# A change to a kernel

A Trainium2 kernel in raw Bass for eight cores. Each change is traced through the code before it is run; then its result is given, and at the end why.

## The inputs

From the reference program:

~~~python
kernel_name = 'mk_cond_resid_d2_seqx_r8_9a8d7d'
~~~

The reference program's inputs, by name, type and shape, before any split over the cores:

~~~text
x: float32 [128, 32, 256]
itok_Bx257_0_4111: int32 [128, 257]
itok_B_37_3939: int32 [128]
itok_B_0_7: int32 [128]
fside_8xS_0: float32 [8, 32]
L0_cond_Wq: float32 [256, 256]
L0_cond_Wk: float32 [128, 256]
L0_cond_Wv: float32 [128, 256]
L0_cond_Wo: float32 [256, 256]
L0_cond_q_norm_scale: float32 [32]
L0_cond_k_norm_scale: float32 [32]
L0_cond_k_blocks: float32 [4112, 4, 16, 32]
L0_cond_v_blocks: float32 [4112, 4, 16, 32]
L1_cond_weights: float32 [8, 32, 32]
~~~

## The kernel

This version passes the check below. Parts that the changes do not touch are left out, as marked.

~~~python
from contextlib import ExitStack
import concourse.bass as bass
from concourse import mybir
ALU = mybir.AluOpType
ACT = mybir.ActivationFunctionType
AX = mybir.AxisListType.X
F32 = mybir.dt.float32
BF16 = mybir.dt.bfloat16
I32 = mybir.dt.int32
P = 128
NCORES = 8
B, T, D = 128, 32, 256
OB = B // NCORES
G, M, HD = 4, 2, 32
HALF = HD // 2
GH = G * HD
ROW = 2 * GH
BLOCK, NBLK = 16, 257
CBLK = 16 * NBLK
CROWS = CBLK * BLOCK
WINDOW = 128
BT = P // T
QUADS = OB // BT
WIN = 160
REST = WIN - P
TILES = QUADS * (BT + 1)
# ... lines 27 to 30 left out
NROWS = NEW_FIRST + B * T // RUN * RUN_STEP
# ... lines 32 to 35 left out
NW = 3
JW = WINDOW // BLOCK + NW
NSUB = 8
EB = 8
NE = EB * JW
NH = OB // EB
SCALE = float(D) ** -0.5
EPS = 1e-6
BIG = 2.0 ** 100
SB = 32
CELLS = 64
BANK = 512
NTOK = B * T
# ... lines 49 to 55 left out
KV_USES = [("v", 0), ("v", 2), ("v", 4), ("v", 5), ("v", 6), ("v", 7), ("v", 8), ("v", 9), ("o", 0), ("o", 1), ("o", 2), ("o", 3)]
WEIGH_USES = [("v", 1), ("v", 3)]
def offsets(columns):
    at, n = {}, 0
    for name, width in columns:
# ... lines 61 to 70 stand in the diff
def attention_kernel(nc, ints, first, table, table_own, orders, aux, late, weights, xT, xown, rows, out):
    with ExitStack() as ctx:
        def sb(name, shape, dt=F32):
            return ctx.enter_context(nc.sbuf_tensor(name, shape, dt))
        def sem(name):
            return ctx.enter_context(nc.semaphore(name))
        def ps(name, cols):
            return ctx.enter_context(nc.psum_tensor(name, [P, cols], F32))
        xt_ps, pt_ps, o_ps, kv_ps = (ps(n, BANK) for n in ("xt_ps", "pt_ps", "o_ps", "kv_ps"))
        s_ps = ps("s_ps", 4 * BANK)
        def score_bank(i):
            return s_ps[:, i * BANK:(i + 1) * BANK]
        ids_ps, eid_ps, lost_ps, found_ps = score_bank(0), score_bank(1), o_ps, pt_ps
        q_ps, qT_ps = (score_bank(2), score_bank(3)), (pt_ps, score_bank(2))
        sub_ps, bias_ps = score_bank(0), score_bank(1)
        def kv_bank(p):
            return o_ps if ("v", p) in WEIGH_USES else kv_ps
        fst, lat = sb("fst", [P, NFIRST]), sb("lat", [P, NLATE])
        ints_sb = sb("ints_sb", [P, NINT], I32)
        tab = sb("tab", [P, NBLK], I32)
        tab_own = sb("tab_own", [P, NH, NBLK], I32)
        order_raw = sb("order_raw", [P, NORDER])
        wts, aux_sb = sb("wts", [P, NWEIGHT]), sb("aux_sb", [P, NAUX])
        scales = {w: sb(f"scale_{w}", [P, HD]) for w in "qk"}
        scales_s = {w: sb(f"scale_s_{w}", [P, HD]) for w in "qk"}
        xq = sb("xq", [P, QUADS, 2, P])
        x_res = sb("x_res", [P, QUADS, D])
        NSL = IO["subj"][0]
        slot_i, rest_i = sb("slot_i", [P, NSL], I32), sb("rest_i", [P, NSL], I32)
        slot, rest = sb("slot", [P, NSL]), sb("rest", [P, NSL])
        near = sb("near", [P, QUADS + OB])
# ... lines 102 to 108 stand in the diff
        mix = sb("mix", [P, OB, P])
        bias_own, bias = sb("bias_own", [P, QUADS, BT]), sb("bias", [P, QUADS])
        cover = sb("cover", [P, NW, BLOCK], BF16)
# ... lines 112 to 121 stand in the diff
        place = sb("place", [OB, BLOCK], I32)
        main_idx, main_slot = sb("main_idx", [P, SB], I32), sb("main_slot", [P, SB], I32)
        rest_cells = sb("rest_cells", [P, 2, SB], I32)
        rest_rows = sb("rest_rows", [P, 2, QUADS], I32)
        is_new, is_old, phase_new = sb("is_new", [P, TILES], I32), sb("is_old", [P, TILES], I32), sb("phase_new", [P, TILES])
        NT = TILES + QUADS
# ... lines 128 to 130 left out
        cc, ss = ({w: sb(f"{name}_{w}", [P, n, HD]) for w, n in (("k", TILES), ("q", QUADS))} for name in ("cc", "ss"))
        q_raw, q_sq, q_a, q_b, q_rot = (sb(n, [P, QUADS, M * GH]) for n in ("q_raw", "q_sq", "q_a", "q_b", "q_rot"))
        q_sum, q_rin = sb("q_sum", [P, QUADS * M * G]), sb("q_rin", [P, QUADS * M * G])
        qT = sb("qT", [P, QUADS, BT, M, T])
        xgT = [sb(f"xgT{i}", [P, 2, 2, P]) for i in range(2)]
        kv = sb("kv", [P, TILES, ROW])
        k_sq = sb("k_sq", [P, 2, GT, GH])
        k_a, k_b = sb("k_a", [P, GT, GH]), sb("k_b", [P, GT, GH])
        k_sum, k_rin = sb("k_sum", [P, 2, GT * G]), sb("k_rin", [P, 2, GT * G])
        kT = sb("kT", [P, QUADS, BT * WIN])
        start_a, low, last = sb("start_a", [P, QUADS]), sb("low", [P, QUADS]), sb("last", [P, QUADS])
        kept, upper = sb("kept", [P, QUADS, BLOCK]), sb("upper", [P, QUADS, REST])
        mask = sb("mask", [P, QUADS, WIN], BF16)
# ... lines 144 to 150 left out
        oT = [sb(f"oT{i}", [P, M, BT, T]) for i in range(2)]
        ob = sb("ob", [P, QUADS, D])
        def fc(name):
            return fst[:, FO[name][0]:FO[name][1]]
        def lc(name):
            return lat[:, LO[name][0]:LO[name][1]]
        wq = wts[:, WO["wq"][0]:WO["wq"][1]].rearrange("p (c n) -> p c n", c=2)
        wkv = wts[:, WO["wkv"][0]:WO["wkv"][1]].rearrange("p (c n) -> p c n", c=2)
# ... lines 159 to 165 stand in the diff
        rest_tok = rest[:, IO["tok"][0]:IO["tok"][1]]
        ints_in, fst_in, tab_in, own_in, order_in, aux_in, lat_in = (
            sem(n) for n in ("ints_in", "fst_in", "tab_in", "own_in", "order_in", "aux_in", "lat_in"))
        xq_in, wts_in, res_in = (sem(n) for n in ("xq_in", "wts_in", "res_in"))
        row_in = [sem(f"row_in{i}") for i in range(TILES)]
        out_done = sem("out_done")
# ... lines 172 to 180 stand in the diff
        sub_rdy, sub_done, mix_rdy, bias_rdy, mixed_done = (
            sem(n) for n in ("sub_rdy", "sub_done", "mix_rdy", "bias_rdy", "mixed_done"))
        q_proj, q_evac, q_sum_done, q_rin_done, q_halves, q_done, qt_ps_done, qt_done = (
            sem(n) for n in ("q_proj", "q_evac", "q_sum_done", "q_rin_done", "q_halves", "q_done", "qt_ps_done", "qt_done"))
        xt_done, kt_done, x_evac, k_evac, proj_done, sq_done, kv_evac, sum_done, halves_done, k_rin_done, rope_done = (
            sem(n) for n in ("xt_done", "kt_done", "x_evac", "k_evac", "proj_done", "sq_done", "kv_evac", "sum_done", "halves_done", "k_rin_done", "rope_done"))
        masked, half_done, s_done, min_done, exp_done, share_done, pt_done, pt_evac, pv_done = (
            sem(n) for n in ("masked", "half_done", "s_done", "min_done", "exp_done", "share_done", "pt_done", "pt_evac", "pv_done"))
        rest_turned, rest_evac, rest_done, o_evac, wo_done, ob_done = (
            sem(n) for n in ("rest_turned", "rest_evac", "rest_done", "o_evac", "wo_done", "ob_done"))
# ... lines 191 to 197 left out
        PARTS = [(k, slice(0, D), kv_ps) for k in range(QUADS - 1)]
        PARTS += [(QUADS - 1, slice(0, D // 2), kv_ps), (QUADS - 1, slice(D // 2, D), xt_ps)]
# ... lines 200 to 204 left out
            k, cols, _ = PARTS[n]
            engine.wait_ge(ob_done, n + 1)
            engine.dma_start(out[k * P:(k + 1) * P, cols], ob[:, k, cols]).then_inc(out_done, 16)
        @block.sync
# ... lines 209 to 217 stand in the diff
            for n in range(len(PARTS) - 1):
                store(sp, n)
            sp.wait_ge(out_done, 16 * len(PARTS))
        @block.gpsimd
        def _(pool):
            n_chain = [0]
            def link(ins):
# ... lines 225 to 244 stand in the diff
            pool.tensor_tensor(names[:, :, 2, :], wslot[:, :].rearrange("p (w o) -> p w o", o=1).broadcast_to([P, NW, BLOCK]),
                               cover[:, :, :], ALU.mult).then_inc(names_rdy, 1)
            def subject(c):
                pool.tensor_scalar(bias_of[:, c, :], chosen[:, c, :], ac("bias")[:, c:c + 1], None, ALU.mult)
                ins = pool.tensor_tensor(sub_of[:, c, :, :], sub_one[:, c, :].rearrange("p (b t) -> p b t", b=1).broadcast_to([P, OB, T]),
                                         chosen[:, c, :].rearrange("p (b o) -> p b o", o=1).broadcast_to([P, OB, T]), ALU.mult)
                ins.then_inc(sub_rdy, 1)
            pool.wait_ge(near_rdy, 1)
            for c in range(2):
                pool.tensor_scalar(chosen[:, c, :], subj_f, fc("scol")[:, c:c + 1], None, ALU.is_equal)
# ... lines 255 to 265 stand in the diff
                if i % 2 == 0 and i >= 8:
                    pool.wait_ge(x_evac, i // 2 - 3)
                pool.indirect_dma_start(kv[:, i, :], None, rows, bass.IndirectOffsetOnAxis(ap=idx, axis=0),
                                        bounds_check=NROWS - 1, oob_is_err=False).then_inc(row_in[i], 16)
# ... lines 270 to 273 left out
            for k in range(0, QUADS, 2):
                quarter_rows(k)
                pool.wait_ge(rest_rdy, BT)
                for n in (k, k + 1):
                    gather_rows(REST_TILE[n], rest_rows[:, 0, n:n + 1])
                quarter_rows(k + 1)
# ... lines 280 to 287 stand in the diff
                act.wait_ge(ang_rdy, 1)
                A(sin[:, :, :], red[:, :, :], ACT.Sin)
                A(cos[:, :, :], cosarg[:, :, :], ACT.Sin, bias=fc("halfpi")).then_inc(sin_done, 1)
            def queries(h):
                act.wait_ge(q_proj, h + 1)
                t = slice(2 * h, 2 * h + 2)
                A(q_raw[:, t, :].rearrange("p t n -> p (t n)"), q_ps[h], ACT.Copy)
                A(q_sq[:, t, :].rearrange("p t n -> p (t n)"), q_ps[h], ACT.Square, scale=HD ** -0.5).then_inc(q_evac, 1)
# ... lines 296 to 302 stand in the diff
                act.wait_ge(sub_done, 1)
                act.wait_ge(mix_zeroed, 1)
                for r in range(BT):
                    part = slice(r * T, (r + 1) * T)
                    ins = A(mix[part, :, r * T:(r + 1) * T], sub_ps[part, :].rearrange("p (b t) -> p b t", b=OB), ACT.Copy)
                ins.then_inc(mix_rdy, 1)
            def evac_x(p):
# ... lines 310 to 312 left out
                A(xgT[p % 2][:, :, :, :].rearrange("p t c q -> p (t c q)"), xt_ps[:, :], ACT.Copy).then_inc(x_evac, 1)
            def squares(p):
# ... lines 315 to 319 left out
                A(k_sq[:, g % 2, at:at + 2, :], kv_bank(p)[:, :].rearrange("p (t n) -> p t n", t=2)[:, :, 0:GH], ACT.Square,
                  scale=HD ** -0.5).then_inc(sq_done, 1)
            def inverse_roots(sums, roots, done):
                A(roots, sums, ACT.Ln, bias=fc("eps")).then_inc(act_chain, 1)
                n_act[0] += 1
                act.wait_ge(act_chain, n_act[0])
                A(roots, roots, ACT.Exp, scale=-0.5).then_inc(done, 1)
# ... lines 327 to 333 left out
            def evac_q():
                for k in range(QUADS):
                    act.wait_ge(qt_ps_done, k // 2 + 1)
                    A(qT[:, k, :, :, :].rearrange("p j m t -> p m j t"),
                      qT_ps[k // 2][:, k % 2 * M * P:(k % 2 + 1) * M * P].rearrange("p (m j t) -> p m j t", m=M, j=BT), ACT.Copy,
                      scale=-SCALE).then_inc(qt_done, 1)
            def evac_k(g):
                act.wait_ge(kt_done, g + 1)
                t0, t1 = GROUPS[g]
                if t1 - t0 == BT:
                    k = MAIN_TILE.index(t0)
                    ins = A(kT[:, k, :].rearrange("p (j n) -> p j n", n=WIN)[:, :, 0:P], xt_ps[:, :].rearrange("p (j n) -> p j n", n=P), ACT.Copy)
                else:
                    k = REST_TILE.index(t0)
                    ins = A(kT[:, k:k + 2, :].rearrange("p k (j n) -> p k j n", n=WIN)[:, :, :, P:WIN],
                            xt_ps[:, 0:2 * P].rearrange("p (k j n) -> p k j n", k=2, n=REST), ACT.Copy)
                ins.then_inc(k_evac, 1)
            def exps(b):
# ... lines 352 to 355 left out
                for m in range(M):
                    ins = A(prob[k % 2][:, m, j * WIN:(j + 1) * WIN], score_bank(b % 4)[:, m * WIN:(m + 1) * WIN], ACT.Exp,
                            bias=nmax[b // 2 % 2][:, b % 2, m:m + 1], scale=-1.0, accum_out=rsum[k % 2][:, j, m:m + 1])
                ins.then_inc(exp_done, 1)
            def evac_p(b):
# ... lines 361 to 363 left out
                A(pT[b % 2][:, :, :].rearrange("p m q -> p (m q)"), pt_ps[:, 0:M * P], ACT.Copy).then_inc(pt_evac, 1)
            def evac_rest(k):
# ... lines 366 to 370 left out
                for j in range(BT):
                    part = slice(j * REST, (j + 1) * REST)
                    ins = A(pT_rest[part, j, :, :].rearrange("p m q -> p (m q)"), pt_ps[part, M * P:2 * M * P], ACT.Copy)
                ins.then_inc(rest_evac, 1)
            def evac_o(k):
                act.wait_ge(rest_done, k + 1)
                if k >= 2:
                    act.wait_ge(wo_done, k - 1)
# ... lines 379 to 386 stand in the diff
            sines()
            masks()
            squares(0)
            evac_x(1)
# ... lines 391 to 463 left out
            store(act, QUADS)
        @block.vector
        def _(dve):
            n_chain = [0]
            def link(ins):
                n_chain[0] += 1
# ... lines 470 to 476 stand in the diff
                link(V.tensor_tensor(a, pos[:, :].rearrange("p (t o) -> p t o", o=1).broadcast_to(shape),
                                     fc("inv").rearrange("p (o d) -> p o d", o=1).broadcast_to(shape), ALU.mult))
                link(V.tensor_scalar(n_turns, a, INV2PI, MAGIC, ALU.mult, ALU.add))
                link(V.tensor_scalar(n_turns, n_turns, MAGIC, None, ALU.subtract))
                for c in TWO_PI:
                    link(V.scalar_tensor_tensor(r, n_turns, -c, a if c == TWO_PI[0] else r, ALU.mult, ALU.add))
# ... lines 483 to 488 stand in the diff
            V.tensor_copy(slot[:, :], slot_i[:, :])
# ... lines 490 to 521 stand in the diff
                ins = V.scalar_tensor_tensor(
# ... lines 523 to 533 stand in the diff
                ins = V.scalar_tensor_tensor(
                    value[:, w, :, :], lost_ps[:, w * BLOCK:(w + 1) * BLOCK].rearrange("p (a o) -> p a o", a=1).broadcast_to([P, 3, BLOCK]),
                    0.0, names[:, w, :, :], ALU.is_equal, ALU.mult)
            ins.then_inc(value_rdy, 1)
# ... lines 538 to 543 stand in the diff
            dve.wait_ge(found_done, 1)
            dve.wait_ge(pool_zeroed, 2)
            def plane(a):
                return found_ps[:, a * CELLS:(a + 1) * CELLS]
            V.tensor_copy(new_row[:, :], plane(0))
            link(V.tensor_copy(cells[:, 1, :], plane(2)))
            link(V.tensor_tensor(new_row[:, :], new_row[:, :], plane(1), ALU.add))
            link(V.tensor_tensor(cells[:, 0, :], new_row[:, :], old_row[:, :], ALU.max))
            link(V.copy_predicated(cells[0:OB, :, 0:BLOCK], place[:, :].rearrange("p (a o) -> p a o", a=1).broadcast_to([OB, 2, BLOCK]),
                                   cells[0:OB, :, 2 * BLOCK:3 * BLOCK]))
# ... lines 554 to 556 left out
            link(ins)
# ... lines 558 to 560 left out
            link(V.transpose(main_slot[:, :], cells[:, 1, 0:SB]))
# ... lines 562 to 573 left out
            V.tensor_scalar(new_0, idx_0, float(NEW_FIRST), None, ALU.is_ge)
            V.tensor_scalar(new_1, idx_1, float(NEW_FIRST), None, ALU.is_ge)
            link(V.tensor_scalar(new_r, of_rest(rest_rows[:, 0, :]), float(NEW_FIRST), None, ALU.is_ge))
            V.tensor_scalar(pos[:, TILES:NT], tok_p, fc("tcol"), None, ALU.add)
            link(V.tensor_scalar(phase_new[:, :], is_new[:, :], fc("phase"), None, ALU.mult))
            V.tensor_scalar(is_old[:, :], is_new[:, :], 0, None, ALU.is_equal)
# ... lines 580 to 582 left out
            V.scalar_tensor_tensor(pos_0, slot_0, float(BLOCK), ph_0, ALU.mult, ALU.add)
            V.scalar_tensor_tensor(pos_1, slot_1, float(BLOCK), ph_1, ALU.mult, ALU.add)
            link(V.scalar_tensor_tensor(pos_r, of_rest(rest_rows[:, 1, :]), float(BLOCK), ph_r, ALU.mult, ALU.add))
            angles()
            def query_sums():
                dve.wait_ge(q_evac, 2)
                V.tensor_reduce(q_sum[:, :], q_sq[:, :, :].rearrange("p t (h d) -> p (t h) d", d=HD), AX, ALU.add).then_inc(q_sum_done, 1)
            def bounds():
                V.tensor_scalar(start_a[:, :], rest_tok, fc("tcol"), float(T - 1), ALU.add, ALU.subtract)
                link(V.tensor_scalar(low[:, :], tok_p, -1.0, float(WINDOW - 1), ALU.mult, ALU.add))
                link(V.scalar_tensor_tensor(low[:, :], low[:, :], fc("tcol"), rest_tok, ALU.max, ALU.add))
                V.tensor_scalar(low[:, :], low[:, :], 1.0, BIG, ALU.add, ALU.mult).then_inc(low_rdy, 1)
# ... lines 595 to 601 stand in the diff
            def kept_mask():
                dve.wait_ge(mask_rdy, QUADS + 1)
                V.tensor_tensor(mask[:, :, 0:BLOCK], mask[:, :, 0:BLOCK], kept[:, :, :], ALU.mult).then_inc(mask_kept, 1)
            def own_bias():
                dve.wait_ge(sub_done, 1)
                link(V.tensor_tensor(bias_own[:, :, :], bias_ps[:, 0:OB].rearrange("p (k j) -> p k j", j=BT),
                                     fc("own").rearrange("p (k j) -> p k j", k=1).broadcast_to([P, QUADS, BT]), ALU.mult))
                V.tensor_reduce(bias[:, :], bias_own[:, :, :], AX, ALU.add).then_inc(bias_rdy, 1)
            def scale_tables():
                dve.wait_ge(lat_in, 16)
                for w in "qk":
                    ins = V.tensor_scalar(scales[w][:, :], lc("scale_" + w), 1.0, None, ALU.add)
                link(ins)
                for w in "qk":
                    V.tensor_scalar(scales_s[w][:, 0:HALF], scales[w][:, HALF:HD], -1.0, None, ALU.mult)
                    ins = V.tensor_copy(scales_s[w][:, HALF:HD], scales[w][:, 0:HALF])
                link(ins)
            def tables(w, first, n):
                for dest, src, sc in ((cc[w], cos, scales[w]), (ss[w], sin, scales_s[w])):
                    ins = V.tensor_tensor(dest[:, :, :].rearrange("p t (h d) -> p t h d", h=2),
                                          src[:, first:first + n, :].rearrange("p t (h d) -> p t h d", h=1).broadcast_to([P, n, 2, HALF]),
                                          sc[:, :].rearrange("p (t h d) -> p t h d", t=1, h=2).broadcast_to([P, n, 2, HALF]), ALU.mult)
                return ins
            def rope_tables():
                dve.wait_ge(sin_done, 1)
                tables("q", TILES, QUADS)
                link(tables("k", 0, TILES))
                link(V.copy_predicated(cc["k"][:, :, :], is_old[:, :].rearrange("p (t o) -> p t o", o=1).broadcast_to([P, TILES, HD]),
                                       ones[:, 0:HD].rearrange("p (t d) -> p t d", t=1).broadcast_to([P, TILES, HD])))
# ... lines 631 to 638 left out
            def query_halves():
                halves(q_b[:, :, :], q_raw[:, :, :], ss["q"], M * G, QUADS)
                V.tensor_tensor(
                    q_a[:, :, :].rearrange("p t (h d) -> p t h d", d=HD), q_raw[:, :, :].rearrange("p t (h d) -> p t h d", d=HD),
                    cc["q"][:, :, :].rearrange("p t (o d) -> p t o d", o=1).broadcast_to([P, QUADS, M * G, HD]), ALU.mult).then_inc(q_halves, 1)
# ... lines 644 to 655 left out
            def group_halves(g):
# ... lines 657 to 659 left out
                V.tensor_reduce(k_sum[:, k, 0:n * G], k_sq[:, k, 0:n, :].rearrange("p t (h d) -> p (t h) d", d=HD), AX, ALU.add).then_inc(sum_done, 1)
# ... lines 661 to 695 left out
            def result(n):
# ... lines 697 to 699 left out
                V.tensor_scalar(ob[:, k, cols], projected(n), bias[:, k:k + 1], None, ALU.add).then_inc(ob_done, 1)
# ... lines 701 to 760 left out
        def _(pe):
            mm, tr = nc.tensor.matmul, nc.tensor.transpose
            def queries(h):
                for t in (2 * h, 2 * h + 1):
                    for ch in range(2):
                        ins = mm(q_ps[h][:, (t % 2) * 256:(t % 2 + 1) * 256], xq[:, t, ch, :], wq[:, ch, :], start=(ch == 0), stop=(ch == 1))
# ... lines 767 to 775 left out
                    what, n = uses[at - 1]
                    pe.wait_ge(kv_evac if what == "v" else ob_done, n + 1)
            def turn_x(p):
                free_turn(("x", p))
# ... lines 780 to 786 stand in the diff
                free_bank(WEIGH_USES if ("v", p) in WEIGH_USES else KV_USES, ("v", p))
                for t in range(2):
                    for ch in range(2):
                        ins = mm(kv_bank(p)[:, t * ROW:(t + 1) * ROW], xgT[p % 2][:, t, ch, :], wkv[:, ch, :], start=(ch == 0), stop=(ch == 1))
                ins.then_inc(proj_done, 1)
            def turn_k(g):
# ... lines 793 to 806 stand in the diff
                pe.wait_ge(old_rdy, 1)
                for c in range(2):
                    mm(sub_ps, ac("same"), sub_of[:, c, :, :].rearrange("p b t -> p (b t)"), start=(c == 0), stop=(c == 1))
                for c in range(2):
                    ins = mm(bias_ps[:, 0:OB], ac("same"), bias_of[:, c, :], start=(c == 0), stop=(c == 1))
                ins.then_inc(sub_done, 1)
            def mix_x(n):
                k, cols, bank = PARTS[n]
# ... lines 815 to 817 left out
                if bank is xt_ps:
# ... lines 819 to 821 left out
                for j in range(BT):
                    part = slice(j * T, (j + 1) * T)
                    ins = mm(projected(n)[part, :], mix[part, BT * k + j, part], x_res[part, k, cols], start=True, stop=False)
                ins.then_inc(mixed_done, 1)
            def masks(u):
# ... lines 827 to 831 left out
                elif u == 1:
                    pe.wait_ge(q_evac, 2)
                    pe.wait_ge(qt_done, QUADS)
                else:
                    pe.wait_ge(exp_done, 2 * u - 2)
                for b in (2 * u, 2 * u + 1):
                    k, j = batch_of(b)
                    mm(score_bank(b % 4)[:, 0:M * WIN], one_hot[:, j, :], mask[:, k, :].rearrange("p (m s) -> p m s", m=1).broadcast_to([P, M, WIN]),
# ... lines 840 to 848 left out
            def first_scores(u):
                pe.wait_ge(k_evac, keys_of(u // 2))
                if u == 0:
                    pe.wait_ge(qt_done, QUADS)
# ... lines 853 to 858 left out
            def turn_p(b):
# ... lines 860 to 867 left out
                for m in range(M):
                    ins = mm(pt_ps[:, m * P:(m + 1) * P], prob[k % 2][:, m, j * WIN:j * WIN + P], share[:, b % (2 * BT), m, :], start=True, stop=True)
                ins.then_inc(pt_done, 1)
            def turn_rest(k):
                pe.wait_ge(pt_evac, BT * (k + 1))
                for m in range(M):
                    for j in range(BT):
                        ins = mm(pt_ps[j * REST:(j + 1) * REST, (M + m) * P:(M + m + 1) * P], prob[k % 2][:, m, j * WIN + P:(j + 1) * WIN],
                                 share[:, (BT * k + j) % (2 * BT), m, :], start=True, stop=True)
                ins.then_inc(rest_turned, 1)
            def weigh(b):
# ... lines 879 to 884 left out
                for g in range(G):
                    ins = mm(o_ps[g * HD:(g + 1) * HD, j * M * T:(j + 1) * M * T], kv[:, MAIN_TILE[k] + j, GH + g * HD:GH + (g + 1) * HD],
                             pT[b % 2][:, g // 2, g % 2 * M * T:(g % 2 + 1) * M * T], start=(j == 0), stop=False)
                ins.then_inc(pv_done, 1)
            def weigh_rest(k):
                pe.wait_ge(rest_evac, k + 1)
                for g in range(G):
                    ins = mm(o_ps[g * HD:(g + 1) * HD, 0:BT * M * T], kv[:, REST_TILE[k], GH + g * HD:GH + (g + 1) * HD],
                             pT_rest[:, :, g // 2, g % 2 * M * T:(g % 2 + 1) * M * T], start=False, stop=True)
                ins.then_inc(rest_done, 1)
            def out_proj(n):
                k, cols, _ = PARTS[n]
                pe.wait_ge(o_evac, k + 1)
                pe.wait_ge(mixed_done, MIXED.index(n) + 1)
                for m in range(M):
                    ins = mm(projected(n), oT[k % 2][:, m, :, :].rearrange("p b t -> p (b t)"), wo[:, m, cols], start=False, stop=(m == M - 1))
# ... lines 901 to 921 stand in the diff
            at_block = {j: divmod(j, 2) for j in range(JW - NW)} | {JW - 3: (1, 2), JW - 2: (1, 3), JW - 1: (0, 2)}
            for j, (c, q) in at_block.items():
                for w in range(NW):
                    ins = mm(planes[c * SB:c * SB + OB, :, q * BLOCK:(q + 1) * BLOCK], match[:, w, j, :],
                             value[:, w, :, :].rearrange("p a o -> p (a o)"), start=(w == 0), stop=(w == NW - 1))
            ins.then_inc(found_done, 1)
            pe.wait_ge(xq_in, 16)
            pe.wait_ge(wts_in, 16)
            for h in range(2):
                queries(h)
            pe.wait_ge(aux_in, 16)
            pe.wait_ge(match_rdy, 1)
            subjects()
            turn_x(0)
            project(0)
# ... lines 937 to 1035 left out
def host_constants(q_scale, k_scale, wo, wsub, fside):
    import numpy as np
    p = np.arange(P)
    e = np.arange(P)
    j_of = e // EB
    group_c = np.where(j_of < 8, j_of // 2, np.where(j_of < 10, 1, 0))
    group_q = np.where(j_of < 8, j_of % 2, np.where(j_of == 9, 3, 2))
    def bits(a):
# ... lines 1044 to 1051 stand in the diff
        "target": np.stack([SB * group_c + EB * h + e % EB for h in range(NH)], axis=1),
        "group": group_q[:, None],
        "run_at": (RUN_STEP * (RUN_FIRST + p * T // RUN))[:, None],
        "run_in": (p * T % RUN)[:, None],
        "inv": np.tile(np.float32(1) / np.power(np.float32(10000), np.arange(HALF, dtype=np.float32) / np.float32(HALF)), (P, 1)),
        "halfpi": np.full((P, 1), HALF_PI),
        "eps": np.full((P, 1), EPS),
        "scol": p[:, None] // T + BT * np.arange(2)[None, :],
        "own": (p // T)[:, None] == np.arange(BT)[None, :],
    }
    x = {
# ... lines 1063 to 1069 stand in the diff
        "scale_k": np.tile(k_scale, (P, 1)),
        "one_hot": bits(p[:, None, None] == (T * np.arange(BT)[:, None] + np.arange(P)[None, :] % T)[None, :, :]).reshape(P, BT * P // 2),
        "wo": wo,
    }
    d = np.arange(2 * NW - 1)[:, None]
    order = np.where(d < NW - 1, np.arange(P)[None, :] <= p[:, None, None], np.arange(P)[None, :] < p[:, None, None])
    def joined(d, at):
        return np.ascontiguousarray(np.concatenate([np.asarray(d[n], np.float32) for n in at], axis=1))
    return joined(f, FO), joined(x, AO), joined(u, LO), np.ascontiguousarray(bits(order).reshape(P, NORDER))
def build(nc, arrays):
    args = [nc.dram_tensor(f"in_{name}", shape, dt, kind="ExternalInput").ap() for name, shape, dt in arrays]
    out = nc.dram_tensor("out", (OB * T, D), F32, kind="ExternalOutput").ap()
    attention_kernel(nc, *args, out)
def kernel(x, itok_Bx257_0_4111, itok_B_37_3939, itok_B_0_7, fside_8xS_0, L0_cond_Wq, L0_cond_Wk, L0_cond_Wv,
           L0_cond_Wo, L0_cond_q_norm_scale, L0_cond_k_norm_scale, L0_cond_k_blocks, L0_cond_v_blocks,
           L1_cond_weights):
    import numpy as np
    import concourse.bacc as bacc
    from concourse.bass_utils import run_bass_kernel_spmd as run
    a = np.asarray
    xf = a(x).reshape(B * T, D)
    rows = np.zeros((NROWS, ROW), np.float32)
    rows[:CROWS, :GH] = a(L0_cond_k_blocks).transpose(0, 2, 1, 3).reshape(CROWS, GH)
    rows[:CROWS, GH:] = a(L0_cond_v_blocks).transpose(0, 2, 1, 3).reshape(CROWS, GH)
    for r in range(NTOK // RUN):
        rows[NEW_FIRST + r * RUN_STEP:NEW_FIRST + r * RUN_STEP + RUN] = xf[r * RUN:(r + 1) * RUN]
    wq = a(L0_cond_Wq).reshape(G, M, HD, D).transpose(1, 0, 2, 3).reshape(M * GH, D).T
    wo = a(L0_cond_Wo).reshape(D, G, M, HD).transpose(2, 1, 3, 0).reshape(M * GH, D)
    first, aux, late, orders = host_constants(a(L0_cond_q_norm_scale), a(L0_cond_k_norm_scale),
                                              wo.reshape(M, P, D).transpose(1, 0, 2).reshape(P, M * D), a(L1_cond_weights), a(fside_8xS_0))
    wkv = np.concatenate([a(L0_cond_Wk), a(L0_cond_Wv)], axis=0).T
    shared = {
        "table": a(itok_Bx257_0_4111), "first": first, "orders": orders, "aux": aux, "late": late,
        "weights": np.concatenate([w.reshape(2, P, ROW).transpose(1, 0, 2).reshape(P, 2 * ROW) for w in (wq, wkv)], axis=1),
# ... lines 1104 to 1109 left out
    for core in range(NCORES):
# ... lines 1111 to 1114 left out
        ints[:NE, IO["entry"][0]:IO["entry"][1]] = np.tile(po.reshape(NH, EB).T, (JW, 1))
# ... lines 1116 to 1118 left out
        mine = dict(shared, ints=ints, xown=xo.reshape(QUADS, P, D).transpose(1, 0, 2), xT=xo.reshape(QUADS, P, 2, P).transpose(3, 0, 2, 1),
                    table_own=np.tile(shared["table"][own].reshape(NH, EB, NBLK).transpose(1, 0, 2), (JW, 1, 1)))
# ... lines 1121 to 1125 left out
~~~

## The check

Each version is built for the chip and then run in the instruction-level simulator with its race detector on. The run must end, and the outputs must be finite and agree with the reference within bounds. A version can fail by a data race, a semaphore race, a deadlock, NaN or inf, wrong values, a read of memory that it has not written, or a refusal by the build. The simulator fills memory that was never written with NaN and refuses most reads of bytes that still belong to an earlier tile. The race detector takes semaphore waits and drains, with what follows from them, as order. Queue order serves between TensorE's matmuls and transposes, except in the row-tile case below; on another engine it does not order a compute instruction's write after an earlier compute instruction's read, whatever the distance. It also counts as data races, when nothing orders them, two engines on one PSUM bank and 32-partition quadrant, reads included; two matmuls from different row tiles of one tiling mode into one bank and quadrant; and two Pool instructions in which different Q7 cores both read or both write the same 16 partitions, the cores being counted from each operand's start partition. A wait on an engine's compute instruction covers its earlier compute instructions. Most reads of SBUF or PSUM bytes last written under another tensor's name are refused, padding included.

## Change 1, to the kernel above

~~~diff
--- before.py
+++ after.py
@@ -61,10 +61,10 @@
         at[name] = (n, n + width)
         n += width
     return at, n
-FO, NFIRST = offsets([("iota", NBLK), ("pcol", 1), ("jcol", 1), ("tcol", 1), ("phase", 1), ("target", NH), ("group", 1), ("run_at", 1),
+FO, NFIRST = offsets([("jcol", 1), ("tcol", 1), ("phase", 1), ("target", NH), ("group", 1), ("run_at", 1),
                       ("run_in", 1), ("inv", HALF), ("halfpi", 1), ("eps", 1), ("scol", 2), ("own", BT)])
 LO, NLATE = offsets([("scale_q", HD), ("scale_k", HD), ("one_hot", BT * P // 2), ("wo", M * D)])
-AO, NAUX = offsets([("wsub", 2 * T), ("bias", 2), ("same", P), ("ident", P)])
+AO, NAUX = offsets([("wsub", 2 * T), ("bias", 2), ("same", P)])
 WO, NWEIGHT = offsets([("wq", 2 * M * GH), ("wkv", 2 * ROW)])
 NORDER = (2 * NW - 1) * P // 2
 IO, NINT = offsets([("all", 1), ("entry", NH), ("own", 1), ("tok", QUADS), ("subj", OB)])
@@ -102,7 +102,6 @@
         wslot, eslot = sb("wslot", [P, NW]), sb("eslot", [NE, NH])
         wid, eid = sb("wid", [P, NW]), sb("eid", [NE, NH])
         junk = sb("junk", [P, NW + NH, NBLK])
-        diag_w, diag_e = sb("diag_w", [P, NW, P]), sb("diag_e", [NE, NH, NE])
         target, diag_g = sb("target", [NE, NH, P]), sb("diag_g", [NE, NH, CELLS // BLOCK])
         chosen, sub_one = sb("chosen", [P, 2, OB]), sb("sub_one", [P, 2, T])
         sub_of, bias_of = sb("sub_of", [P, 2, OB, T]), sb("bias_of", [P, 2, OB])
@@ -112,10 +111,11 @@
         in_run = sb("in_run", [P, NW * BLOCK])
         names = sb("names", [P, NW, 3, BLOCK])
         ones = sb("ones", [P, P])
-        nothing = sb("nothing", [P, BANK], BF16)
+        nothing = sb("nothing", [P, 3 * CELLS], BF16)
+        iota, apart, ident = sb("iota", [P, NBLK]), sb("apart", [P, P]), sb("ident", [P, P])
         later = sb("later", [P, NW, NW, P], BF16)
         match = sb("match", [P, NW, JW, OB], BF16)
-        near_ids = sb("near_ids", [P, NH * NE])
+        near_far = sb("near_far", [P, NH * NE])
         value = sb("value", [P, NW, 3, BLOCK], BF16)
         old_row, new_row = sb("old_row", [P, CELLS]), sb("new_row", [P, CELLS])
         cells = sb("cells", [P, 2, CELLS], I32)
@@ -159,7 +159,6 @@
         wo = lc("wo").rearrange("p (m d) -> p m d", m=M)
         def ac(name):
             return aux_sb[:, AO[name][0]:AO[name][1]]
-        ident = ac("ident")
         one_hot = lc("one_hot").bitcast(BF16).rearrange("p (j q) -> p j q", j=BT)
         order = order_raw[:, :].bitcast(BF16).rearrange("p (w b) -> p w b", b=P)
         tok_p, subj_f = near[:, 0:QUADS], near[:, QUADS:QUADS + OB]
@@ -172,9 +171,9 @@
         chain, act_chain, pool_chain, pool_zeroed, mix_zeroed, rest_zeroed = (
             sem(n) for n in ("chain", "act_chain", "pool_chain", "pool_zeroed", "mix_zeroed", "rest_zeroed"))
         near_rdy, target_rdy, wslot_rdy, cover_rdy, names_rdy = (sem(n) for n in ("near_rdy", "target_rdy", "wslot_rdy", "cover_rdy", "names_rdy"))
-        diag_rdy, ids_done, later_rdy, lost_done = (sem(n) for n in ("diag_rdy", "ids_done", "later_rdy", "lost_done"))
-        near_ids_rdy, match_rdy, value_rdy, old_rdy, found_done = (
-            sem(n) for n in ("near_ids_rdy", "match_rdy", "value_rdy", "old_rdy", "found_done"))
+        iota_rdy, ident_rdy, wid_rdy, eid_rdy, group_rdy = (sem(n) for n in ("iota_rdy", "ident_rdy", "wid_rdy", "eid_rdy", "group_rdy"))
+        ids_done, near_done, own_done, later_rdy, lost_done = (sem(n) for n in ("ids_done", "near_done", "own_done", "later_rdy", "lost_done"))
+        match_rdy, value_rdy, old_rdy, found_done = (sem(n) for n in ("match_rdy", "value_rdy", "old_rdy", "found_done"))
         idx_rdy, rest_rdy = sem("idx_rdy"), sem("rest_rdy")
         low_rdy, upper_rdy, mask_rdy, mask_kept, ang_rdy, sin_done = (
             sem(n) for n in ("low_rdy", "upper_rdy", "mask_rdy", "mask_kept", "ang_rdy", "sin_done"))
@@ -209,9 +208,8 @@
         def _(sp):
             sp.dma_start(ints_sb[:, :], ints).then_inc(ints_in, 16)
             sp.dma_start(tab[:, :], table).then_inc(tab_in, 16)
-            sp.dma_start(tab_own[0:NE, :, :], table_own).then_inc(own_in, 16)
-            sp.dma_start(order_raw[:, :], orders).then_inc(order_in, 16)
             sp.dma_start(aux_sb[:, :], aux).then_inc(aux_in, 16)
+            sp.dma_start(xq[:, :, :, :], xT).then_inc(xq_in, 16)
             sp.dma_start(wts[:, :], weights).then_inc(wts_in, 16)
             sp.dma_start(lat[:, :], late).then_inc(lat_in, 16)
             sp.dma_start(x_res[:, :, :], xown).then_inc(res_in, 16)
@@ -225,20 +223,23 @@
                 n_chain[0] += 1
                 ins.then_inc(pool_chain, 1)
                 pool.wait_ge(pool_chain, n_chain[0])
+            pool.iota(apart[:, :], [[1, P]], base=0, channel_multiplier=-1, allow_small_or_imprecise_dtypes=True).then_inc(iota_rdy, 1)
+            pool.iota(iota[:, :], [[1, NBLK]], base=0, channel_multiplier=0, allow_small_or_imprecise_dtypes=True).then_inc(iota_rdy, 1)
             pool.memset(nothing[:, :], 0.0).then_inc(pool_zeroed, 1)
             pool.memset(ones[:, :], 1.0)
             pool.memset(cover[:, 1, :], 1.0)
             pool.memset(cells[:, :, :], 0).then_inc(pool_zeroed, 1)
             pool.memset(pT_rest[:, :, :, :], 0.0).then_inc(rest_zeroed, 1)
             pool.wait_ge(fst_in, 16)
+            pool.wait_ge(iota_rdy, 2)
             pool.wait_ge(wslot_rdy, 1)
-            pool.tensor_scalar(cover[:, 0, :], fc("iota")[:, 0:BLOCK], rest[:, 0:1], None, ALU.is_ge)
-            ins = pool.tensor_scalar(cover[:, 2, :], fc("iota")[:, 0:BLOCK], rest[:, 0:1], None, ALU.is_lt)
+            pool.tensor_scalar(cover[:, 0, :], iota[:, 0:BLOCK], rest[:, 0:1], None, ALU.is_ge)
+            ins = pool.tensor_scalar(cover[:, 2, :], iota[:, 0:BLOCK], rest[:, 0:1], None, ALU.is_lt)
             ins.then_inc(cover_rdy, 1)
             for h in range(NH):
-                ins = pool.tensor_scalar(target[:, h, :], fc("iota")[0:NE, 0:P], fc("target")[0:NE, h:h + 1], None, ALU.is_equal)
+                ins = pool.tensor_scalar(target[:, h, :], iota[0:NE, 0:P], fc("target")[0:NE, h:h + 1], None, ALU.is_equal)
             ins.then_inc(target_rdy, 1)
-            link(pool.tensor_scalar(in_run[:, :], fc("iota")[:, 0:NW * BLOCK], rest[:, 0:1], fc("run_in"), ALU.subtract, ALU.add))
+            link(pool.tensor_scalar(in_run[:, :], iota[:, 0:NW * BLOCK], rest[:, 0:1], fc("run_in"), ALU.subtract, ALU.add))
             pool.wait_ge(cover_rdy, 1)
             pool.tensor_scalar(names[:, :, 0, :], cover[:, :, :], fc("run_at"), None, ALU.mult)
             pool.tensor_tensor(names[:, :, 1, :], in_run[:, :].rearrange("p (w o) -> p w o", w=NW), cover[:, :, :], ALU.mult)
@@ -255,11 +256,6 @@
             pool.wait_ge(aux_in, 16)
             link(pool.tensor_tensor(sub_one[:, :, :], ac("wsub").rearrange("p (c t) -> p c t", c=2),
                                     ac("same")[:, 0:T].rearrange("p (c t) -> p c t", c=1).broadcast_to([P, 2, T]), ALU.add))
-            w = NW - 1
-            pool.wait_ge(near_ids_rdy, 1)
-            pool.tensor_scalar(match[:, w, :, :].rearrange("p j (h b) -> p h j b", h=NH),
-                               near_ids[:, :].rearrange("p (h j b) -> p h j b", h=NH, j=JW),
-                               wid[:, w:w + 1], None, ALU.is_equal).then_inc(match_rdy, 1)
             for c in range(2):
                 subject(c)
             def gather_rows(i, idx):
@@ -280,8 +276,9 @@
         @block.scalar
         def _(act):
             act.dma_start(fst[:, :], first).then_inc(fst_in, 16)
+            act.dma_start(tab_own[0:NE, :, :], table_own).then_inc(own_in, 16)
+            act.dma_start(order_raw[:, :], orders).then_inc(order_in, 16)
             nc.scalar.preload_act_table(ACT.Sin)
-            act.dma_start(xq[:, :, :, :], xT).then_inc(xq_in, 16)
             A = nc.scalar.activation
             n_act = [0]
             def sines():
@@ -296,7 +293,7 @@
             def masks():
                 act.wait_ge(low_rdy, 1)
                 for k in range(QUADS):
-                    A(mask[:, k, 0:WINDOW], fc("iota")[:, 0:WINDOW], ACT.Relu, bias=low[:, k:k + 1], scale=-BIG).then_inc(mask_rdy, 1)
+                    A(mask[:, k, 0:WINDOW], iota[:, 0:WINDOW], ACT.Relu, bias=low[:, k:k + 1], scale=-BIG).then_inc(mask_rdy, 1)
                 act.wait_ge(upper_rdy, 1)
                 A(mask[:, :, WINDOW:WIN], upper[:, :, :], ACT.Copy, scale=BIG).then_inc(mask_rdy, 1)
             def evac_mix():
@@ -379,8 +376,15 @@
                 A(oT[k % 2][:, :, :, :].rearrange("p m b t -> p b m t"), o_ps[:, 0:BT * M * T].rearrange("p (b m t) -> p b m t", b=BT, m=M), ACT.Copy)\
                     .then_inc(o_evac, 1)
             act.wait_ge(fst_in, 16)
-            act.wait_ge(ids_done, 2)
-            A(near_ids[:, :], eid_ps[:, 0:NH * NE], ACT.Copy).then_inc(near_ids_rdy, 1)
+            w = NW - 1
+            act.wait_ge(iota_rdy, 2)
+            act.wait_ge(wid_rdy, NW)
+            act.wait_ge(near_done, 1)
+            A(near_far[:, :], eid_ps[:, 0:NH * NE], ACT.Square, bias=wid[:, w:w + 1], scale=-1.0).then_inc(act_chain, 1)
+            n_act[0] += 1
+            act.wait_ge(act_chain, n_act[0])
+            A(match[:, w, :, :].rearrange("p j (h b) -> p h j b", h=NH), near_far[:, :].rearrange("p (h j b) -> p h j b", h=NH, j=JW),
+              ACT.Relu, bias=1.0, scale=-1.0).then_inc(match_rdy, 1)
             queries(0)
             queries(1)
             evac_x(0)
@@ -470,7 +474,7 @@
                 ins.then_inc(chain, 1)
                 dve.wait_ge(chain, n_chain[0])
             V = nc.vector
-            iota16 = fc("iota")[:, 0:BLOCK]
+            iota16 = iota[:, 0:BLOCK]
             def angles():
                 shape = [P, NT, HALF]
                 a, n_turns, r = ang[:, :, :], turns_of[:, :, :], red[:, :, :]
@@ -483,6 +487,8 @@
                 link(V.tensor_scalar(r, r, PI_IN, -PI_IN, ALU.min, ALU.max))
                 V.scalar_tensor_tensor(cosarg[:, :, :], r, -1.0, r, ALU.mult, ALU.min).then_inc(ang_rdy, 1)
             V.memset(mix[:, :, :], 0.0).then_inc(mix_zeroed, 1)
+            dve.wait_ge(iota_rdy, 2)
+            V.tensor_scalar(ident[:, :], apart[:, :], 0.0, None, ALU.is_equal).then_inc(ident_rdy, 1)
             dve.wait_ge(ints_in, 16)
             V.tensor_scalar(slot_i[:, :], ints_sb[:, 0:NSL], 4, None, ALU.arith_shift_right)
             link(V.tensor_scalar(rest_i[:, :], ints_sb[:, 0:NSL], BLOCK - 1, None, ALU.bitwise_and))
@@ -490,32 +496,20 @@
             V.tensor_copy(near[:, :], ints_sb[:, IO["tok"][0]:NINT]).then_inc(near_rdy, 1)
             link(V.tensor_copy(rest[:, :], rest_i[:, :]))
             dve.wait_ge(fst_in, 16)
-            V.tensor_scalar(wslot[:, :], fc("iota")[:, 0:NW], slot[:, 0:1], float(NBLK - 1), ALU.add, ALU.min).then_inc(wslot_rdy, 1)
+            V.tensor_scalar(wslot[:, :], iota[:, 0:NW], slot[:, 0:1], float(NBLK - 1), ALU.add, ALU.min).then_inc(wslot_rdy, 1)
             link(V.tensor_scalar(eslot[:, :], slot[0:NE, 1:1 + NH], fc("jcol")[0:NE, :], 0.0, ALU.add, ALU.max))
             V.tensor_scalar(eslot[:, :], eslot[:, :], float(NBLK - 1), None, ALU.min)
             own = IO["own"][0]
             link(V.tensor_scalar(place[:, :], iota16[0:OB, :], rest[0:OB, own:own + 1], None, ALU.is_le))
             dve.wait_ge(tab_in, 16)
             for w in range(NW):
-                ins = V.scalar_tensor_tensor(junk[:, w, :], fc("iota"), wslot[:, w:w + 1], tab[:, :], ALU.is_equal, ALU.mult,
-                                             accum_out=wid[:, w:w + 1])
-            link(ins)
-            for w in range(NW):
-                ins = V.scalar_tensor_tensor(diag_w[:, w, :], fc("iota")[:, 0:P], fc("pcol"), wid[:, w:w + 1].broadcast_to([P, P]),
-                                             ALU.is_equal, ALU.mult)
-            ins.then_inc(diag_rdy, 1)
+                V.scalar_tensor_tensor(junk[:, w, :], iota[:, :], wslot[:, w:w + 1], tab[:, :], ALU.is_equal, ALU.mult,
+                                       accum_out=wid[:, w:w + 1]).then_inc(wid_rdy, 1)
             dve.wait_ge(own_in, 16)
             for h in range(NH):
-                ins = V.scalar_tensor_tensor(junk[0:NE, NW + h, :], fc("iota")[0:NE, :], eslot[:, h:h + 1], tab_own[0:NE, h, :],
-                                             ALU.is_equal, ALU.mult, accum_out=eid[:, h:h + 1])
-            link(ins)
-            for h in range(NH):
-                V.scalar_tensor_tensor(diag_e[:, h, :], fc("iota")[0:NE, 0:NE], fc("pcol")[0:NE, :], eid[:, h:h + 1].broadcast_to([NE, NE]),
-                                       ALU.is_equal, ALU.mult)
-            for h in range(NH):
-                ins = V.scalar_tensor_tensor(diag_g[:, h, :], fc("iota")[0:NE, 0:CELLS // BLOCK], fc("group")[0:NE, :],
-                                             eid[:, h:h + 1].broadcast_to([NE, CELLS // BLOCK]), ALU.is_equal, ALU.mult)
-            ins.then_inc(diag_rdy, 1)
+                V.scalar_tensor_tensor(junk[0:NE, NW + h, :], iota[0:NE, :], eslot[:, h:h + 1], tab_own[0:NE, h, :],
+                                       ALU.is_equal, ALU.mult, accum_out=eid[:, h:h + 1]).then_inc(eid_rdy, 1)
+            dve.wait_ge(wid_rdy, NW)
             dve.wait_ge(ids_done, 1)
             dve.wait_ge(order_in, 16)
             for w in range(NW):
@@ -523,11 +517,16 @@
                     later[:, w, :, :].rearrange("p w b -> p (w b)"), ids_ps[:, 0:NW * P], wid[:, w:w + 1],
                     order[:, NW - 1 - w:2 * NW - 1 - w, :].rearrange("p w b -> p (w b)"), ALU.is_equal, ALU.mult)
             ins.then_inc(later_rdy, 1)
-            dve.wait_ge(near_ids_rdy, 1)
+            dve.wait_ge(near_done, 1)
             for w in range(NW - 1):
                 V.tensor_scalar(match[:, w, :, :].rearrange("p j (h b) -> p h j b", h=NH),
                                 eid_ps[:, 0:NH * NE].rearrange("p (h j b) -> p h j b", h=NH, j=JW),
                                 wid[:, w:w + 1], None, ALU.is_equal)
+            dve.wait_ge(eid_rdy, NH)
+            for h in range(NH):
+                ins = V.scalar_tensor_tensor(diag_g[:, h, :], iota[0:NE, 0:CELLS // BLOCK], fc("group")[0:NE, :],
+                                             eid[:, h:h + 1].broadcast_to([NE, CELLS // BLOCK]), ALU.is_equal, ALU.mult)
+            ins.then_inc(group_rdy, 1)
             dve.wait_ge(lost_done, 1)
             dve.wait_ge(names_rdy, 1)
             for w in range(NW):
@@ -538,6 +537,7 @@
             def f4(a):
                 return a.rearrange("p (q o) -> p q o", o=BLOCK)
             NQ = CELLS // BLOCK
+            dve.wait_ge(own_done, 1)
             V.scalar_tensor_tensor(f4(old_row[:, :]), eid_ps[:, 256:256 + NQ].rearrange("p (q o) -> p q o", o=1).broadcast_to([P, NQ, BLOCK]),
                                    float(BLOCK), iota16.rearrange("p (q o) -> p q o", q=1).broadcast_to([P, NQ, BLOCK]), ALU.mult, ALU.add)\
                 .then_inc(old_rdy, 1)
@@ -595,7 +595,7 @@
                 def bc(a, n):
                     return a.rearrange("p (k o) -> p k o", o=1).broadcast_to([P, QUADS, n])
                 def io(n):
-                    return fc("iota")[:, 0:n].rearrange("p (k o) -> p k o", k=1).broadcast_to([P, QUADS, n])
+                    return iota[:, 0:n].rearrange("p (k o) -> p k o", k=1).broadcast_to([P, QUADS, n])
                 V.tensor_tensor(kept[:, :, :], io(BLOCK), bc(start_a[:, :], BLOCK), ALU.is_ge)
                 link(V.tensor_scalar(last[:, :], start_a[:, :], float(T), None, ALU.add))
                 V.tensor_tensor(upper[:, :, :], io(REST), bc(last[:, :], REST), ALU.is_ge).then_inc(upper_rdy, 1)
@@ -780,7 +780,7 @@
                 for t in range(2):
                     pe.wait_ge(row_in[2 * p + t], 16)
                     for ch in range(2):
-                        ins = tr(xt_ps[:, (t * 2 + ch) * P:(t * 2 + ch + 1) * P], kv[:, 2 * p + t, ch * P:(ch + 1) * P], ident)
+                        ins = tr(xt_ps[:, (t * 2 + ch) * P:(t * 2 + ch + 1) * P], kv[:, 2 * p + t, ch * P:(ch + 1) * P], ident[:, :])
                 ins.then_inc(xt_done, 1)
             def project(p):
                 pe.wait_ge(x_evac, p + 1)
@@ -793,14 +793,14 @@
                 pe.wait_ge(rope_done, g + 1)
                 free_turn(("k", g))
                 for n, i in enumerate(range(*GROUPS[g])):
-                    ins = tr(xt_ps[:, n * P:(n + 1) * P], kv[:, i, 0:GH], ident)
+                    ins = tr(xt_ps[:, n * P:(n + 1) * P], kv[:, i, 0:GH], ident[:, :])
                 ins.then_inc(kt_done, 1)
             def turn_q():
                 pe.wait_ge(q_done, 1)
                 for h in range(2):
                     for t in (2 * h, 2 * h + 1):
                         for m in range(M):
-                            ins = tr(qT_ps[h][:, ((t % 2) * M + m) * P:((t % 2) * M + m + 1) * P], q_rot[:, t, m * GH:(m + 1) * GH], ident)
+                            ins = tr(qT_ps[h][:, ((t % 2) * M + m) * P:((t % 2) * M + m + 1) * P], q_rot[:, t, m * GH:(m + 1) * GH], ident[:, :])
                     ins.then_inc(qt_ps_done, 1)
             def subjects():
                 pe.wait_ge(sub_rdy, 2)
@@ -901,21 +901,27 @@
                 ins.then_inc(wo_done, 1)
             pe.wait_ge(pool_zeroed, 1)
             mm(found_ps[:, 0:3 * CELLS], nothing[:, 0:P], nothing[:, 0:3 * CELLS], start=True, stop=True)
-            pe.wait_ge(diag_rdy, 1)
-            pe.wait_ge(pool_zeroed, 2)
-            mm(ids_ps[:, 0:NW * P], ones[:, :], diag_w[:, :, :].rearrange("p w b -> p (w b)"), start=True, stop=True).then_inc(ids_done, 1)
-            pe.wait_ge(diag_rdy, 2)
-            mm(eid_ps[:, 0:NH * NE], ones[0:NE, :], diag_e[:, :, :].rearrange("p h e -> p (h e)"), start=True, stop=True)
-            pe.wait_ge(target_rdy, 1)
+            pe.wait_ge(ident_rdy, 1)
+            for w in range(NW):
+                pe.wait_ge(wid_rdy, w + 1)
+                ins = mm(ids_ps[:, w * P:(w + 1) * P], wid[:, w:w + 1].broadcast_to([P, P]), ident[:, :], start=True, stop=True)
+            ins.then_inc(ids_done, 1)
             for h in range(NH):
-                ins = mm(eid_ps[:, 256:256 + CELLS // BLOCK], target[:, h, :], diag_g[:, h, :], start=(h == 0), stop=(h == NH - 1))
-            ins.then_inc(ids_done, 1)
+                pe.wait_ge(eid_rdy, h + 1)
+                ins = mm(eid_ps[:, h * NE:(h + 1) * NE], eid[:, h:h + 1].broadcast_to([NE, P]), ident[0:NE, 0:NE], start=True, stop=True)
+            ins.then_inc(near_done, 1)
             pe.wait_ge(later_rdy, 1)
             pe.wait_ge(cover_rdy, 1)
             for w in range(NW):
                 for w2 in range(NW):
                     ins = mm(lost_ps[:, w * BLOCK:(w + 1) * BLOCK], later[:, w2, w, :], cover[:, w2, :], start=(w2 == 0), stop=(w2 == NW - 1))
             ins.then_inc(lost_done, 1)
+            pe.wait_ge(group_rdy, 1)
+            pe.wait_ge(target_rdy, 1)
+            for h in range(NH):
+                ins = mm(eid_ps[:, 256:256 + CELLS // BLOCK], target[:, h, :], diag_g[:, h, :], start=(h == 0), stop=(h == NH - 1))
+            ins.then_inc(own_done, 1)
+            pe.wait_ge(pool_zeroed, 2)
             pe.wait_ge(value_rdy, 1)
             pe.wait_ge(match_rdy, 1)
             planes = found_ps[:, 0:3 * CELLS].rearrange("p (a n) -> p a n", a=3)
@@ -1044,8 +1050,6 @@
         f = np.ascontiguousarray(a, np.float32)
         return (f.view(np.uint32) >> 16).astype(np.uint16).view(np.float32)
     f = {
-        "iota": np.tile(np.arange(NBLK), (P, 1)),
-        "pcol": p[:, None],
         "jcol": (p // EB - WINDOW // BLOCK)[:, None],
         "tcol": (p % T)[:, None],
         "phase": (p % BLOCK)[:, None],
@@ -1063,7 +1067,6 @@
         "wsub": wsub.reshape(2, P, T).transpose(1, 0, 2).reshape(P, 2 * T),
         "bias": fside.reshape(2, P).T,
         "same": (p % T)[:, None] == (p % T)[None, :],
-        "ident": np.eye(P),
     }
     u = {
         "scale_q": np.tile(q_scale, (P, 1)),
~~~

### Trace

1. Hunks in order.
 - Offsets: `iota` and `pcol` leave FO, `ident` leaves AO; `host_constants` drops the same names.
 - SBUF: `diag_w`, `diag_e` and `near_ids` go. `iota`, `apart`, `ident` and `near_far` come, and `nothing` shrinks to 192 columns.
 - Semaphores: `diag_rdy` and `near_ids_rdy` go. `iota_rdy`, `ident_rdy`, `wid_rdy`, `eid_rdy`, `group_rdy`, `near_done` and `own_done` come.
 - SP/ACT queues: `tab_own` and `order_raw` move to ACT, `xq` to SP.
 - Pool: two iotas added; the `match` plane w=2 is removed.
 - ACT: `masks` reads `iota`; the head now makes `near_far` and match plane 2 from `eid_ps`.
 - DVE: `ident` is made; the wid/eid lookups increment per instruction; diagonals go; `diag_g` moves after the matches; a wait on `own_done` is added.
 - PE: ids by broadcast weights times `ident`; `own` matmuls move after `lost`; `pool_zeroed` 2 moves down.

2. Are the generated constants written before every read? Pool writes `apart` and `iota` with `.then_inc(iota_rdy, 1)` each, so 2 is reached only after both. Pool, DVE and ACT each execute `wait_ge(iota_rdy, 2)` ahead of their first reads. DVE writes `ident` and increments `ident_rdy`; PE waits for 1 before the first id matmul, and its later transposes follow that wait. `apart[p, n]` is n - p, so `is_equal` 0.0 gives the identity. All 128 rows are filled.

3. Are offsets and sizes consistent? `joined(f, FO)` walks the names of FO, and `fst` is sized by the new `NFIRST`; the dropped dictionary keys match the dropped names. `nothing[:, 0:P]` and `nothing[:, 0:3 * CELLS]` reach 128 and 192 of 192 columns. NW = 3, JW = 8 + 3 = 11, NE = 88, NH = 2, so `near_far` has 176 columns. SBUF loses two diagonal tensors (384 + 176 columns) and gains 257 + 128 + 128, with `nothing` smaller as well, so space does not grow.

4. Do the new matmuls compute the same ids? For w = 0, the stationary operand is `wid[:, 0:1].broadcast_to([P, P])` with K = 128 and M = 128, and the moving one is `ident`. Output [m, n] = sum over k of wid[k] * ident[k, n] = wid[n]. w = 1 fills columns 128 to 255, and w = 2 fills 256 to 383. Each has `start=True`; a later start clears the bank's bits but not its data, and nothing accumulates onto the earlier columns. For eid, h = 0 fills columns 0 to 87 and h = 1 fills 88 to 175, with K = 88. The values are equal to those of the old ones-times-diagonal product.

5. Are the counted waits sound? DVE instruction w increments `wid_rdy` to w + 1; PE waits 1, 2, 3, and ACT and DVE wait 3. `eid_rdy` goes 1, 2 with PE waits 1, 2 and a DVE wait of 2. One engine's in-order completions supply each count, so no different increment can meet a wait. The removed `link(ins)` after wid is replaced by `dve.wait_ge(wid_rdy, NW)` ahead of the `later` reads, and that after eid by `dve.wait_ge(eid_rdy, NH)` ahead of `diag_g`. `eslot`'s second write is covered by the link on `place`.

6. Can the chain deadlock? PE: ids need wid and ident; near needs eid; `lost` needs `later_rdy` and `cover_rdy`; `own` needs `group_rdy` and `target_rdy`. DVE reaches `group_rdy` after `ids_done` and `near_done`, without any need of `lost_done` or `own_done`. Then it waits `lost_done`, `names_rdy` and later `own_done`. PE gives `own_done` without needing `value_rdy`. ACT needs only `fst_in`, iota, wid and near. No cycle appears, and the loads issued by ACT precede its waits.

7. Does ACT's replacement give 0 or 1? `Square` with scale -1 and bias wid gives (wid - eid)^2, followed by a wait on `act_chain`. `Relu` of 1 - that gives 1 when equal and 0 for any integer difference. Values are right, and the bf16 store holds both exactly. PE waits `match_rdy` for plane 2 and `value_rdy`, a later DVE instruction, for planes 0 and 1.

8. Who touches score bank 1 after `near_done`, and in what order? `eid_ps` is `score_bank(1)`. ACT reads it in `A(near_far[:, :], eid_ps[:, 0:NH * NE], ACT.Square, ...)` after `act.wait_ge(near_done, 1)`. DVE reads it in `V.tensor_scalar(match[:, w, ...], eid_ps[:, 0:NH * NE]...)` for w = 0, 1 after `dve.wait_ge(near_done, 1)`. Formerly DVE waited on `near_ids_rdy`, which ACT's read incremented; that wait was removed. Does any other path order the pair? From ACT's read the only increment is `act_chain`, waited on by ACT alone, then `match_rdy`, waited on by PE after `own_done`. DVE waits on none of these before its matches. In the other direction ACT's waits are `fst_in`, `iota_rdy`, `wid_rdy` and `near_done`, all met before DVE's match reads. Both cover all 128 partitions, so all four quadrants of one bank are read by two engines with no order. The PSUM page of the Trainium skill counts ScalarE read against VectorE read as a collision, and the check counts it too.

9. Does the PE write into the same bank fare better? The `own` matmuls write `eid_ps[:, 256:260]` after `lost_done`'s matmuls, `group_rdy` and `target_rdy`. `group_rdy` comes from a DVE instruction after both DVE match reads, so DVE is covered. Nothing waits for ACT's `Square` read: `pe.wait_ge(match_rdy, 1)` stands after the `own` matmuls. So a TensorE write and a ScalarE read of bank 1 are also unordered. DVE's `old_row` read after `own_done` is unordered with ACT's read in the same way.

10. Remaining place: `subjects()` writes bank 1 as `bias_ps` after `match_rdy` and `old_rdy`, so both readers are finished there. `ones` is no longer read by PE for ids; the DVE use follows `pool_zeroed` 2.

11. Weighing: values, counts and initialisation hold. The fault met first is the unordered ACT and DVE reading of `eid_ps` following one `near_done`, released by the same increment and present on every schedule as a missing edge; the PE `own` write against the ACT read comes behind it. The forecast is a data race by PSUM bank conflict.

Verdict before the run: it fails with a data race (chance of passing: 4 in 100).

### Result

The version failed with a data race.

~~~text
PsumBankConflict: PSUM bank conflict (core 0): Activation READ(s_ps) and the earlier DVE READ(s_ps) both use PSUM bank 5, partitions 0-31, and nothing orders them: the earlier instruction is DVE instruction #21 and engine Activation is only synchronized with DVE instructions through #16.
Prior Instruction I-472 : DVE TensorScalarPtr out=[dt.bfloat16@match_set+176:[[528, 128], [8, 2], [16, 11], [1, 8]]] in=[dt.float32@s_ps_set+512:[[2048, 128], [1, 176]], dt.float32@wid_set+1:[[3, 128], [1, 1]]] op0=AluOpType.is_equal reverse0=False op1=AluOpType.bypass reverse1=False apply_transpose=False is_tensor_scalar_addr=False is_scalar_tensor_tensor=False is_tensor_tensor_scan=False negate_second_output=False 
Current Instruction I-179 : ACT Activation wait:S[near_done]>=1 out=[dt.float32@near_far_set:[[176, 128], [1, 176]]] in=[dt.float32@s_ps_set+512:[[2048, 128], [1, 176]], dt.float32@wid_set+2:[[3, 128], [1, 1]], -1, 0] func=ActivationFunctionType.Square  update:S[act_chain]++1
~~~

## Trying a fix

Step 8 found this fault. PSUM bank 5 is eid_ps, the slice at s_ps_set+512; DVE instruction #21 (I-472) is the w = 1 match read, and I-179 is the Square. near_done reaches back only through the second eid lookup, #16. Ordering DVE after the Square also closes step 9.

~~~diff
--- before.py
+++ after.py
@@ -174,5 +174,6 @@
         iota_rdy, ident_rdy, wid_rdy, eid_rdy, group_rdy = (sem(n) for n in ("iota_rdy", "ident_rdy", "wid_rdy", "eid_rdy", "group_rdy"))
         ids_done, near_done, own_done, later_rdy, lost_done = (sem(n) for n in ("ids_done", "near_done", "own_done", "later_rdy", "lost_done"))
-        match_rdy, value_rdy, old_rdy, found_done = (sem(n) for n in ("match_rdy", "value_rdy", "old_rdy", "found_done"))
+        near_read, match_rdy, value_rdy, old_rdy, found_done = (
+            sem(n) for n in ("near_read", "match_rdy", "value_rdy", "old_rdy", "found_done"))
         idx_rdy, rest_rdy = sem("idx_rdy"), sem("rest_rdy")
         low_rdy, upper_rdy, mask_rdy, mask_kept, ang_rdy, sin_done = (
@@ -381,7 +382,6 @@
             act.wait_ge(wid_rdy, NW)
             act.wait_ge(near_done, 1)
-            A(near_far[:, :], eid_ps[:, 0:NH * NE], ACT.Square, bias=wid[:, w:w + 1], scale=-1.0).then_inc(act_chain, 1)
-            n_act[0] += 1
-            act.wait_ge(act_chain, n_act[0])
+            A(near_far[:, :], eid_ps[:, 0:NH * NE], ACT.Square, bias=wid[:, w:w + 1], scale=-1.0).then_inc(near_read, 1)
+            act.wait_ge(near_read, 1)
             A(match[:, w, :, :].rearrange("p j (h b) -> p h j b", h=NH), near_far[:, :].rearrange("p (h j b) -> p h j b", h=NH, j=JW),
               ACT.Relu, bias=1.0, scale=-1.0).then_inc(match_rdy, 1)
@@ -518,5 +518,5 @@
                     order[:, NW - 1 - w:2 * NW - 1 - w, :].rearrange("p w b -> p (w b)"), ALU.is_equal, ALU.mult)
             ins.then_inc(later_rdy, 1)
-            dve.wait_ge(near_done, 1)
+            dve.wait_ge(near_read, 1)
             for w in range(NW - 1):
                 V.tensor_scalar(match[:, w, :, :].rearrange("p j (h b) -> p h j b", h=NH),
~~~

The Square raises near_read once, and both ACT and DVE wait for 1, so the match reads follow it. near_done is implied through ACT. group_rdy comes from DVE after those reads, so the own matmuls and the old_row read follow the Square too. ACT needs nothing of DVE beyond the lookups, so no cycle arises. act_chain starts one lower, with n_act in step. The remaining risks are one more semaphore and a fault in left-out lines that the first stop hid. Chance of passing: 88 in 100.

The patched version passed the check.

The run confirms that one edge from ACT's `Square` to DVE's matches satisfies the detector, for the two reads and, through `group_rdy`, for the `own` matmuls and the `old_row` read; the patched version was not run on a chip. The patch cures the fault. It gives up the overlap of the two reads, which the bank did not allow anyway. The generated constants and the direct id matmuls stay, and the printed code shows no further place to mend.

## Why change 1 failed

The deciding rule is in the check and in the PSUM page of the Trainium skill: two engines may not use one bank and 32-partition quadrant without order, reads included. Before the change, DVE waited on `near_ids_rdy`, which ACT's copy out of the bank incremented. That page measured ScalarE reads against VectorE reads there as raising `PSUM_COLLISION`, mostly with wrong data. A chip would be harmed whenever the two reads overlap; this pair was not run there.

The trace in hindsight. The forecast was right. Step 8 decided it, and the message confirms its pair.

Step 5 holds: the wait on `place`'s own increment also covers the earlier write of `eslot`.

Step 9's further pairs, the `own` write and the `old_row` read against ACT's read, follow from the printed code but were not reported. In the patched version the same edge orders them, since `group_rdy` comes from DVE after its matches. Step 10's claim about `subjects()` holds through `match_rdy` and `old_rdy`.

To carry over. When a change lets a second engine wait on the producer of a PSUM tile directly, instead of on the first reader, check whether both readers, and the next writer of that bank, are still ordered by bank and quadrant, reads against reads included.
